# A change to a kernel

A Trainium2 kernel in raw Bass. Each change is traced through the code before it is run; then its result is given, and at the end why.

## The inputs

From the reference program:

~~~python
kernel_name = 'mk_macaron_d2_jaxref_r8_792da3'
~~~

The reference program's inputs, by name, type and shape:

~~~text
L0_attn_x: float32 [1, 2048, 128]
L0_attn_wq: float32 [128, 128]
L0_attn_wk: float32 [128, 128]
L0_attn_wv: float32 [128, 128]
L0_attn_wo: float32 [128, 128]
L0_attn_bo: float32 [128]
L0_ffn_Wr: float32 [8, 128]
L0_ffn_W1: float32 [8, 128, 512]
L0_ffn_b1: float32 [8, 512]
L0_ffn_Wo: float32 [512, 128]
L0_ffn_bo: float32 [128]
L0_ffn_gamma: float32 [128]
L0_ffn_beta: float32 [128]
L1_attn_W: float32 [384, 128]
L1_attn_b: float32 [384]
L1_ffn_W1: float32 [512, 128]
L1_ffn_b1: float32 [512]
L1_ffn_W2: float32 [128, 512]
L1_ffn_b2: float32 [128]
~~~

## The kernel

This version passes the check below. Parts that the changes do not touch are left out, as marked.

~~~python
from contextlib import ExitStack
import concourse.bass as bass
from concourse import mybir
F32 = mybir.dt.float32
BF16 = mybir.dt.bfloat16
F16 = mybir.dt.float16
I32 = mybir.dt.int32
ALU = mybir.AluOpType
ACT = mybir.ActivationFunctionType
AX = mybir.AxisListType
P = 128
T = 2048
D = 128
NB = T // P
CH = 512
NCH = T // CH
BPC = CH // P
H = 16
DH = D // H
G = 4
NG = H // G
SCALE = float(DH) ** -0.5
E = 8
HID = 512
HT = HID // P
# ... lines 26 to 34 stand in the diff
COLS = P // SLOT
MAX_ROW = TERMS * DH
MAX_PARTS = 2
MAX_UNIT = 16384.0
VW = 32
# ... lines 40 to 49 left out
    def wait(self):
        if self.count:
            self.engine.wait_ge(self.semaphore, self.count)
def macaron_layers(nc, x_in, wq, wk, wv, wo, bo, wr, w1, b1, wo2, bo2, gamma, beta,
# ... lines 54 to 57 left out
    def sb(name, shape, dt=F32):
        if name not in buffers:
            buffers[name] = stack.enter_context(nc.sbuf_tensor(name, shape, dt))
        return buffers[name]
    def sem(name):
        names[0] += 1
        return stack.enter_context(nc.semaphore(f"{name}_{names[0]}"))
    with stack:
        blk = stack.enter_context(nc.Block())
        psum = stack.enter_context(nc.psum_tensor("psum", [P, 8, CH], F32))
        x_res = sb("x_res", [P, NB, D])
        ident = sb("ident", [P, P])
        ident_bf = sb("ident_bf", [P, P], BF16)
        later_keys = sb("later_keys", [P, P], BF16)
        ones_mat = sb("ones_mat", [P, P])
        xn = sb("xn", [P, NB, D])
        xn_t = sb("xn_t", [P, T])
        hidden = sb("hidden", [P, 2, HT, CH])
        parts = sb("parts", [P, 8 * 2 * CH], F16)
        x_plus = sb("x_plus", [P, NB, D])
        q_slots = sb("q_slots", [P, NG, T], F16)
# ... lines 79 to 89 left out
        w1_parts = sb("w1_parts", [P, E, 2, HID], F16)
        w1_scale = sb("w1_scale", [P, 1])
        unscale = sb("unscale", [P, 1])
        b1_parts = sb("b1_parts", [P, HID], BF16)
        wo2_sb = sb("wo2_sb", [P, HT, D])
        bo2_bc = sb("bo2_bc", [P, D])
        gamma_half = sb("gamma_half", [P, D])
        beta_half = sb("beta_half", [P, D])
# ... lines 98 to 112 left out
        region_dram = nc.dram_tensor("expert_regions", [E * T, D], F32, kind="Internal").ap()
        sorted_dram = nc.dram_tensor("sorted_rows", [TILES * P, D], F32, kind="Internal").ap()
# ... lines 115 to 151 left out
        def norm_apply(dve, s, dst, src, b):
            return dve.tensor_scalar(dst[:, b, :], src[:, b, :], s.mean_var[:, b, 0:1], s.rstd[:, b:b + 1],
                                     ALU.subtract, ALU.mult)
        def bcast_blocks(tile2d, n):
            return tile2d[:, :].rearrange("p (a d) -> p a d", a=1).broadcast_to([P, n, D])
        class Norms:
            def __init__(self, name, order):
                self.ready, self.order = sem(name), order
                self.arrived = None
# ... lines 161 to 167 stand in the diff
                    own(dve.tensor_tensor(x_res[:, rows, :], x_plus[:, rows, :], x_res[:, rows, :], ALU.add))
                norm_stats(dve, own, scratch, x_res, chunk * BPC, BPC)
                norm_rstd(dve, own, scratch, 1e-5, chunk * BPC, BPC)
                for b in range(chunk * BPC, (chunk + 1) * BPC):
                    norm_apply(dve, scratch, xn, x_res, b).then_inc(self.ready, 1)
            PIECES = 6
            def make_piece(self, dve, own, scratch, chunk, piece):
# ... lines 175 to 186 left out
                else:
                    for b in range(b0 + 2 * (piece - 4), b0 + 2 * (piece - 3)):
                        norm_apply(dve, scratch, xn, x_res, b).then_inc(self.ready, 1)
        class Router:
# ... lines 191 to 193 left out
                self.top = sb("top", [P, BPC])
                self.tied = sb("tied", [P, BPC, E])
                self.onehot = sb("onehot", [P, NB, NPART, E], BF16)
                self.before = sb("before", [P, E], BF16)
                self.chunk_sum = sb("chunk_sum", [P, E])
                self.place_f = sb("place_f", [P, NB])
                self.place = sb("place", [P, NB], I32)
                self.onehot_ready, self.placed = sem("onehot_ready"), sem("placed")
            def turned_rows(self, n):
                return xn_t[:, (2 + n % 2) * CH:(3 + n % 2) * CH]
            def transposes(self, pe, bank, n):
                self.norms.wait(pe, self.order[n])
                for i in range(BPC):
                    last = pe.transpose(bank[:, i * P:(i + 1) * P], xn[:, self.order[n] * BPC + i, :], ident[:, :])
                return last
            def logits(self, pe, bank, n):
                for i in range(BPC):
                    last = pe.matmul(bank[:, i * E:(i + 1) * E], self.turned_rows(n)[:, i * P:(i + 1) * P], wr_t[:, :],
                                     start=True, stop=True)
                return last
            def ranks(self, pe, bank, n):
                pe.wait_ge(self.onehot_ready, n + 1)
                if n == 0:
                    pe.wait_ge(sorting_set, 9 + NPART)
                for i in range(BPC):
                    out_i = bank[:, i * E:(i + 1) * E]
                    pe.matmul(out_i, ones_bf[:, :], region_rows[:, :], start=True, stop=False)
                    if n:
                        pe.matmul(out_i, ones_bf[:, :], self.before[:, :], start=False, stop=False)
                    for j in range(i):
                        pe.matmul(out_i, ones_bf[:, :], self.onehot[:, n * BPC + j, 0, :], start=False, stop=False)
                    last = pe.matmul(out_i, earlier[:, :], self.onehot[:, n * BPC + i, 0, :], start=False, stop=True)
# ... lines 226 to 232 stand in the diff
                own.wait()
                own(dve.tensor_reduce(top[:, :], logit[:, :, :], axis=AX.X, op=ALU.max))
                own.wait()
                own(dve.tensor_tensor(tied[:, :, :], logit[:, :, :], per_block(top[:, :]), ALU.is_ge))
                own.wait()
                rank_b = rank[:, :].rearrange("p (a e) -> p a e", a=1).broadcast_to([P, BPC, E])
                own(dve.tensor_tensor(tied[:, :, :], tied[:, :, :], rank_b, ALU.mult))
# ... lines 240 to 247 stand in the diff
                return dve.tensor_tensor(self.tied[:, :, :], bank[:, 0:BPC * E].rearrange("p (b e) -> p b e", e=E),
                                         self.onehot[:, n * BPC:(n + 1) * BPC, 0, :], ALU.mult)
            def take_places(self, dve, own, n):
                blocks = slice(n * BPC, (n + 1) * BPC)
                own(dve.tensor_reduce(self.place_f[:, blocks], self.tied[:, :, :], axis=AX.X, op=ALU.add))
                own(dve.tensor_reduce(self.chunk_sum[:, :], self.onehot[:, blocks, 0, :].rearrange("p b e -> p e b"),
                                      axis=AX.X, op=ALU.add))
                own.wait()
                dve.tensor_copy(self.place[:, blocks], self.place_f[:, blocks]).then_inc(self.placed, 1)
                if n == 0:
                    own(dve.tensor_copy(self.before[:, :], self.chunk_sum[:, :]))
                else:
                    own(dve.tensor_tensor(self.before[:, :], self.before[:, :], self.chunk_sum[:, :], ALU.add))
                own.wait()
        class Projection:
            V_BANK = 3
            def __init__(self, w_qkv, biased, norms, order):
                self.w_qkv, self.biased, self.norms, self.order = w_qkv, biased, norms, order
                self.xnt_psum, self.xnt_ready = sem("xnt_psum"), sem("xnt_ready")
                self.proj_done, self.hi_ready, self.lo_ready = sem("proj_done"), sem("hi_ready"), sem("lo_ready")
# ... lines 268 to 277 left out
            def transposes(self, pe, n):
                self.norms.wait(pe, self.order[n])
                if n >= 2:
                    pe.wait_ge(self.xnt_ready, n)
                for i in range(BPC):
                    last = pe.transpose(self.t_bank(n)[:, i * P:(i + 1) * P], xn[:, self.order[n] * BPC + i, :], ident[:, :])
                last.then_inc(self.xnt_psum, 1)
# ... lines 285 to 299 left out
            def high_parts(self, act, n):
                act.wait_ge(self.xnt_psum, n + 1)
                act.copy(xn_t[:, n * CH:(n + 1) * CH], self.t_bank(n)).then_inc(self.xnt_ready, 1)
                for m in range(2):
                    act.wait_ge(self.proj_done, 2 * n + m + 1)
                    hi = self.parts_of(n, m)[:, 0, :]
# ... lines 306 to 332 left out
        def expert_layer(first, order, given, norms, next_norms, released=None, following=None):
            s1, s2 = NormScratch("norm"), NormScratch("norm_out")
            x_parts = parts[:, 0:4 * CH].rearrange("p (n r t) -> p n r t", n=2, r=2)
            logit = sb("logit", [P, BPC, E])
            top = sb("top", [P, BPC])
            tied = sb("tied", [P, BPC, E])
            onehot = sb("onehot", [P, NB, NPART, E], BF16)
            onehot_t = sb("onehot_t", [NPART * E, 2, CH], BF16)
# ... lines 341 to 345 left out
            xnt_psum, xhi_ready, xnt_ready = sem("xnt_psum"), sem("xhi_ready"), sem("xnt_ready")
            xlo_ready = sem("xlo_ready")
            logits_done, onehot_ready = sem("logits_done"), sem("onehot_ready")
            oht_psum, oht_ready = sem("oht_psum"), sem("oht_ready")
            mask_psum, mask_ready, xmask_ready = sem("mask_psum"), sem("mask_ready"), sem("xmask_ready")
            expert_mm, experts_done = sem("expert_mm"), sem("experts_done")
            gelu_done, down_done, y_ready = sem("gelu_done"), sem("down_done"), sem("y_ready")
# ... lines 353 to 434 left out
                def transposes(n):
                    norms.wait(pe, order[n])
                    if n >= 1:
                        pe.wait_ge(oht_ready, n)
                    for i in range(BPC):
                        last = pe.transpose(psum[:, PREP_BANK, i * P:(i + 1) * P], xn[:, order[n] * BPC + i, :], ident[:, :])
                    last.then_inc(xnt_psum, 1)
                def logits(n):
                    pe.wait_ge(xnt_ready, n + 1)
                    if first and n == 0:
                        pe.wait_ge(weights_on_dve, 2)
                    for i in range(BPC):
                        last = pe.matmul(psum[:, PREP_BANK, i * E:(i + 1) * E], xn_t[:, n * CH + i * P:n * CH + (i + 1) * P],
                                         wr_t[:, :], start=True, stop=True)
                    last.then_inc(logits_done, 1)
# ... lines 450 to 592 left out
                def gelus(n):
                    for t in range(HT):
                        act.wait_ge(experts_done, n * HT + t + 1)
                        if n >= 2:
                            act.wait_ge(down_done, n - 1)
                        act.activation(hidden[:, n % 2, t, :], psum[:, t, :], ACT.Gelu,
                                       scale=unscale[:, 0:1]).then_inc(gelu_done, 1)
# ... lines 600 to 662 left out
            def _(dve):
# ... lines 664 to 673 left out
                    def per_block(ap):
                        return ap.rearrange("p (b a) -> p b a", a=1).broadcast_to([P, BPC, E])
# ... lines 676 to 836 left out
                for k in range(NCH * E):
# ... lines 838 to 868 left out
                        other_weights_c()
                        qk_scales(0)
                    if first and n == 3 and e in (2, 4):
# ... lines 872 to 884 stand in the diff
            tiles_i = sb("tiles_i", [E, 2], I32)
            tiles_bf = sb("tiles_bf", [E, 1], BF16)
            first_tile = sb("first_tile", [E, 2])
            tile_shift = sb("tile_shift", [E, 1])
            shift_diag = sb("shift_diag", [E, E])
            from_first = sb("from_first", [E, TILES])
# ... lines 891 to 941 stand in the diff
                              for i in range(BPC)]
                    pe.wait_ge(lo_ready, n + 1)
                    for t in range(HT):
                        if n >= 1:
                            pe.wait_ge(gelu_done, HT * (n - 1) + t + 1)
                        pe.matmul(psum[:, t, :], b1_parts[:, t * P:(t + 1) * P],
                                  tile_experts[:, n * BPC:(n + 1) * BPC].rearrange("p (k a) -> p k a", a=1).broadcast_to(
                                      [P, BPC, P]), start=True, stop=False)
# ... lines 950 to 984 stand in the diff
                    act.wait_ge(sorted_psum, n + 1)
                    if n >= XBUFS:
# ... lines 987 to 1050 stand in the diff
                    own(dve.tensor_scalar(tiles_i[:, 1:2], tiles_i[:, 0:1], 7, None, ALU.arith_shift_right))
                    own.wait()
                    dve.tensor_copy(tiles_bf[:, :], tiles_i[:, 1:2]).then_inc(table_step, 1)
# ... lines 1054 to 1061 left out
                    dve.scalar_tensor_tensor(out=tile_choice[:, :], in0=tile_rank[0:E, :], scalar=first_tile[:, 1:2],
                                             in1=from_first[:, :], op0=ALU.is_lt, op1=ALU.mult).then_inc(table_step, 1)
                    dve.tensor_scalar(shift_diag[:, :], ident[0:E, 0:E], tile_shift[:, 0:1], float(-P), ALU.mult,
                                      ALU.mult).then_inc(table_step, 1)
                    dve.wait_ge(table_psum, 3)
                    own(dve.tensor_tensor(tile_f[:, :], shift_psum, tile_rank[0:1, :], ALU.add))
                    own.wait()
                    dve.tensor_scalar(tile_i[:, 1, :], tile_f[:, :], float(P), None, ALU.mult).then_inc(table_ready, 1)
                    own(dve.tensor_copy(tile_i[:, 0, :], expert_psum))
# ... lines 1071 to 1088 stand in the diff
                    dve.wait_ge(joined, n + 1)
                    dve.tensor_tensor(x_plus[:, lo:hi, :], psum[:, DOWN_BANK, :].rearrange("p (b d) -> p b d", d=D),
                                      x_plus[:, lo:hi, :], ALU.add).then_inc(y_ready, 1)
                    dve.wait_ge(y_ready, n + 1)
# ... lines 1093 to 1138 stand in the diff
            x_parts = parts[:, 0:4 * CH].rearrange("p (n r t) -> p n r t", n=2, r=2)
            up_done, relu_done, down_done = sem("up_done"), sem("relu_done"), sem("down_done")
            pool_pre, x_ready, stored = sem("pool_pre"), sem("x_ready"), sem("stored")
            @blk.tensor
            def _(pe):
                def features(n):
                    norms.wait(pe, order[n])
                    if n >= 2:
                        pe.wait_ge(lo_ready, n - 1)
                    for i in range(BPC):
                        last = pe.transpose(psum[:, 4 + n % 2, i * P:(i + 1) * P], xn[:, order[n] * BPC + i, :], ident[:, :])
                    last.then_inc(xnt_psum, 1)
                def down(n):
                    if n >= 2:
                        pe.wait_ge(x_ready, n - 1)
                    pe.wait_ge(relu_done, HT * (n + 1))
                    for i in range(BPC):
                        for t in range(HT):
                            last = pe.matmul(psum[:, 6 + n % 2, i * D:(i + 1) * D],
                                             hidden[:, n % 2, t, i * P:(i + 1) * P], tw2_t[:, t, :],
                                             start=(t == 0), stop=(t == HT - 1))
                    last.then_inc(down_done, 1)
                if released:
                    pe.wait_ge(*released)
                features(0)
                for n in range(NCH):
                    pe.wait_ge(lo_ready, n + 1)
                    for t in range(HT):
                        if n >= 1:
                            pe.wait_ge(relu_done, HT * (n - 1) + t + 1)
                        for xp in range(2):
                            last = pe.matmul(psum[:, t, :], tw1_t[:, t, :], x_parts[:, n % 2, xp, :],
                                             start=(xp == 0), stop=(xp == 1))
                        last.then_inc(up_done, 1)
                    if n + 1 < NCH:
                        features(n + 1)
                    elif following:
                        following.transposes(pe, 0)
                    if n >= 1:
                        down(n - 1)
                if following:
                    following.queries_keys(pe, 0)
                down(NCH - 1)
            @blk.scalar
            def _(act):
                def features(n):
                    act.wait_ge(xnt_psum, n + 1)
                    if n >= 2:
                        act.wait_ge(up_done, HT * (n - 1))
                    act.activation(x_parts[:, n % 2, 0, :], psum[:, 4 + n % 2, :], ACT.Copy,
                                   scale=X_SCALE).then_inc(hi_ready, 1)
                features(0)
                for n in range(NCH):
                    for t in range(HT):
                        act.wait_ge(up_done, n * HT + t + 1)
                        if n >= 2:
                            act.wait_ge(down_done, n - 1)
                        act.activation(hidden[:, n % 2, t, :], psum[:, t, :], ACT.Relu,
                                       bias=fb1_col[:, t:t + 1], scale=1.0 / X_SCALE).then_inc(relu_done, 1)
# ... lines 1198 to 1202 left out
            def _(pool):
                for n in range(NCH):
                    lo, hi = order[n] * BPC, (order[n] + 1) * BPC
                    norms.wait(pool, order[n])
# ... lines 1207 to 1209 left out
            def _(dve):
# ... lines 1211 to 1223 left out
                for n in range(NCH):
                    lo, hi = order[n] * BPC, (order[n] + 1) * BPC
# ... lines 1226 to 1238 left out
            def _(sp):
                if last_layer:
                    for n in range(NCH):
                        lo, hi = order[n] * BPC, (order[n] + 1) * BPC
# ... lines 1243 to 1296 left out
        def attention_layer(proj, layer, projected, given, next_norms, next_given, released, router=None):
# ... lines 1298 to 1321 left out
            S_BANKS, O_BANK, RING_BANKS, RING = 0, 4, 5, 3
# ... lines 1323 to 1528 left out
            def _(dve):
# ... lines 1530 to 1535 left out
                for turn, (items, (m_now, _, _, _)) in enumerate(zip(RING_ITEMS, PLAN)):
# ... lines 1537 to 1543 left out
                    for item in items:
# ... lines 1545 to 1548 left out
                        if kind == "scores":
                            s, i, kc, h0, heads = what
                            w = unit_width(s, i, kc)
                            dve.tensor_reduce(part_max[:, step_no[s] % 2, h0:h0 + heads, i, kc],
                                              psum[:, bank, 0:heads * w].rearrange("p (a k) -> p a k", a=heads),
                                              axis=AX.X, op=ALU.max).then_inc(ring_read, 1)
# ... lines 1555 to 1566 left out
                        elif kind == "project":
                            rows = x_res[:, what * BPC:(what + 1) * BPC, :]
# ... lines 1569 to 1584 left out
                        else:
                            (g, c), k = what, step_no[what]
                            rows = psum[:, bank, :].rearrange("p (b h w) -> p b h w", h=G, w=VW)
# ... lines 1588 to 1594 left out
                            if g == NG - 1 and not projected:
                                rows = slice(c * BPC, (c + 1) * BPC)
                                own(dve.tensor_tensor(x_res[:, rows, :], ctx[:, rows, :], x_res[:, rows, :], ALU.add))
                    for s in m_now:
# ... lines 1599 to 1602 left out
                        dve.tensor_reduce(neg_max[:, k % 2, :],
                                          part_max[:, k % 2, :, :, 0:s[1] + 1].rearrange("p h i c -> p (h i) c"),
                                          axis=AX.X, op=ALU.max, negate=True).then_inc(negmax_ready, 1)
# ... lines 1606 to 1614 left out
            def _(sp):
                def slots_of(n):
# ... lines 1617 to 1620 left out
                    for m in range(2):
                        sp.wait_ge(proj.lo_ready, 2 * n + m + 1)
# ... lines 1623 to 1625 left out
                    sp.wait_ge(parts_stored[n % 2], 16 * 2 * TERMS * (n // 2 + 1))
# ... lines 1627 to 1629 left out
                    if n == 0:
                        for h in range(G):
                            load_k_rows(sp, c, h).then_inc(q_landed[c], 16)
                for n in range(NCH - 1):
                    slots_of(n)
                for k, (g, c) in enumerate(STEPS):
                    if k == AHEAD:
                        slots_of(NCH - 1)
                    sp.wait_ge(ring_read, ring_no["max", STEPS[k]] + 1)
                    for r in range(MAX_PARTS):
                        sp.dma_start(q_slots[MAX_ROW + r::SLOT, g, c * CH:(c + 1) * CH],
                                     nm_parts[:, k % 2, r, :]).then_inc(negmax_landed[k % 4], 16)
                for i in range(4):
                    sp.wait_ge(negmax_landed[i], 16 * MAX_PARTS * len(STEPS[i::4]))
# ... lines 1644 to 1657 stand in the diff
        'L0_ffn_b1', 'L0_ffn_Wo', 'L0_ffn_bo', 'L0_ffn_gamma', 'L0_ffn_beta', 'L1_attn_W', 'L1_attn_b', 'L1_ffn_W1',
        'L1_ffn_b1', 'L1_ffn_W2', 'L1_ffn_b2']
_OUT_SHAPE = (1, T, D)
# ... lines 1661 to 1675 left out
~~~

## The check

Each version is built for the chip and then run in the instruction-level simulator with its race detector on. The run must end, and the outputs must be finite and agree with the reference within bounds. A version can fail by a data race, a semaphore race, a deadlock, NaN or inf, wrong values, a read of memory that it has not written, or a refusal by the build. The simulator fills memory that was never written with NaN and refuses most reads of bytes that still belong to an earlier tile.

## Change 1, to the kernel above

~~~diff
--- before.py
+++ after.py
@@ -26,9 +26,10 @@
 X_SCALE = 4096.0
 NEG = -1.0e30
 NPART = 3
-TILES = 24
+DENSE = 1
+TILES = 20
 TGROUPS = TILES // BPC
-assert TILES >= NB + E - 1
+assert TILES >= (NCH - DENSE) * BPC + E - 1
 TERMS = 3
 Q_PARTS, K_PARTS = (0, 1, 0), (0, 0, 1)
 SLOT = 32
@@ -161,7 +162,7 @@
             def wait(self, engine, chunk):
                 engine.wait_ge(self.ready, BPC * (self.order.index(chunk) + 1))
             def make(self, dve, own, scratch, chunk):
-                if self.arrived:
+                if self.arrived and chunk in self.arrived:
                     rows = slice(chunk * BPC, (chunk + 1) * BPC)
                     dve.wait_ge(self.arrived[chunk], 16 * BPC)
                     own.wait()
@@ -226,7 +227,7 @@
                 return last
             def take_logits(self, dve, bank):
                 return dve.tensor_copy(self.logit[:, :, :], bank[:, 0:BPC * E].rearrange("p (b e) -> p b e", e=E))
-            def choose(self, dve, own, n):
+            def choose(self, dve, own, n, copies=1):
                 def per_block(ap):
                     return ap.rearrange("p (b a) -> p b a", a=1).broadcast_to([P, BPC, E])
                 logit, top, tied = self.logit, self.top, self.tied
@@ -240,8 +241,9 @@
                 own.wait()
                 own(dve.tensor_reduce(top[:, :], tied[:, :, :], axis=AX.X, op=ALU.max))
                 own.wait()
-                own(dve.tensor_tensor(self.onehot[:, n * BPC:(n + 1) * BPC, 0, :], tied[:, :, :], per_block(top[:, :]),
-                                      ALU.is_equal))
+                for r in range(copies):
+                    own(dve.tensor_tensor(self.onehot[:, n * BPC:(n + 1) * BPC, r, :], tied[:, :, :],
+                                          per_block(top[:, :]), ALU.is_equal))
                 own.wait()
                 dve.sem_inc(self.onehot_ready, 1)
             def take_ranks(self, dve, bank, n):
@@ -872,13 +874,20 @@
                         qk_scales(e // 2)
                 finish(NCH - 1)
             return y_ready, NCH
-        def sorted_expert_layer(router, norms, next_norms, next_given, released):
+        def hybrid_expert_layer(router, norms, next_norms, next_given, released):
             s1, s2 = NormScratch("norm"), NormScratch("norm_out")
-            XBUFS = 3
+            XBUFS, AHEAD_E, NX = 3, 3, 4
             order, onehot, before, place_f, place = router.order, router.onehot, router.before, router.place_f, router.place
+            sorted_chunks, last = order[:NCH - DENSE], order[NCH - 1]
+            last_rows = slice(last * BPC, (last + 1) * BPC)
+            n_last = NCH - 1
             x_parts = parts[:, 0:2 * XBUFS * CH].rearrange("p (n r t) -> p n r t", n=XBUFS, r=2)
-            x_sorted = q_slots[:, :, :].rearrange("p g t -> p (g t)").bitcast(F32)[:, 0:TILES * D].rearrange(
-                "p (k d) -> p k d", d=D)
+            own_parts = parts[:, 6 * CH:8 * CH].rearrange("p (r t) -> p r t", r=2)
+            x_mask = parts[:, 8 * CH:16 * CH].rearrange("p (k r t) -> p k r t", k=NX, r=2)
+            slots = q_slots[:, :, :].rearrange("p g t -> p (g t)")
+            x_sorted = slots.bitcast(F32)[:, 0:TILES * D].rearrange("p (k d) -> p k d", d=D)
+            mask_sb = slots[:, 2 * TILES * D:2 * TILES * D + NX * CH].rearrange("p (k t) -> p k t", k=NX)
+            onehot_t = sb("onehot_t", [NPART * E, 2, CH], BF16)
             back_e = sb("back_e", [P, NB, E])
             back_f = sb("back_f", [P, NB])
             back = sb("back", [P, NB], I32)
@@ -891,51 +900,53 @@
             tile_choice = sb("tile_choice", [E, TILES])
             tile_f = sb("tile_f", [1, TILES])
             tile_i = sb("tile_i", [1, 2, TILES], I32)
-            T_BANKS, DOWN_BANK, LOGIT_BANK, RANK_BANK = 4, 6, 7, 6
-            xnt_psum, xnt_ready, logits_done = sem("xnt_psum"), sem("xnt_ready"), sem("logits_done")
-            ranked, counted = sem("ranked"), sem("counted")
+            T_BANKS, MASK_BANKS, DOWN_BANK, PREP_BANK = 4, 4, 6, 7
             table_psum, table_step, table_ready, back_ready = (
                 sem("table_psum"), sem("table_step"), sem("table_ready"), sem("back_ready"))
             scattered = sem("scattered")
             group_moved = [sem(f"group_moved{n}") for n in range(TGROUPS)]
             LANDED, STORED = 16 * BPC, 16 * BPC + 16
             sorted_psum, hi_ready, lo_ready = sem("sorted_psum"), sem("hi_ready"), sem("lo_ready")
+            last_on_pe, last_on_act = sem("last_on_pe"), sem("last_on_act")
+            TURNED_PE, LOGITS_PE, CHOICES_PE = 1, 2, 3
+            TURNED_ACT, CHOICES_ACT = 2, 3
+            mask_psum, mask_ready, xmask_ready, expert_mm = (
+                sem("mask_psum"), sem("mask_ready"), sem("xmask_ready"), sem("expert_mm"))
             experts_done, gelu_done, down_done = sem("experts_done"), sem("gelu_done"), sem("down_done")
             joined, y_ready, y_normed, y_scaled = sem("joined"), sem("y_ready"), sem("y_normed"), sem("y_scaled")
-            arrived = [sem(f"rows_arrived{c}") for c in range(NCH)]
+            arrived = {c: sem(f"rows_arrived{c}") for c in sorted_chunks}
             beta_added = sem("beta_added")
             next_norms.arrived = arrived
             def slots_of_group(n):
-                return (n % NCH) * BPC, (n % NCH + 1) * BPC
-            count_psum, first_psum, back_psum = psum[0:E, 0, 0:1], psum[0:E, 1, 0:1], psum[:, 7, 0:E]
+                c = last if n == TGROUPS else sorted_chunks[n % len(sorted_chunks)]
+                return c * BPC, (c + 1) * BPC
+            count_psum, first_psum, back_psum = psum[0:E, 0, 0:1], psum[0:E, 1, 0:1], psum[:, PREP_BANK, 0:E]
             expert_psum, shift_psum = psum[0:1, 2, 0:TILES], psum[0:1, 2, TILES:2 * TILES]
             choice_psum = psum[0:NPART * E, 2, 2 * TILES:3 * TILES]
             @blk.tensor
             def _(pe):
                 def tile_table():
-                    pe.wait_ge(counted, 1)
+                    pe.wait_ge(table_step, 1)
                     pe.matmul(count_psum, before[:, :], ones_bf[:, 0:1], start=True, stop=True).then_inc(table_psum, 1)
-                    pe.wait_ge(table_step, 1)
+                    pe.wait_ge(table_step, 2)
                     pe.matmul(first_psum, earlier[0:E, 0:E], tiles_bf[:, :], start=True,
                               stop=True).then_inc(table_psum, 1)
-                    pe.wait_ge(table_step, 2)
+                    pe.wait_ge(table_step, 3)
                     pe.matmul(expert_psum, expert_no[0:E, :], tile_choice[:, :], start=True, stop=True)
                     pe.matmul(shift_psum, tile_shift[:, :], tile_choice[:, :], start=True, stop=True)
                     pe.matmul(choice_psum, expert_rows[:, :], tile_choice[:, :], start=True,
                               stop=True).then_inc(table_psum, 1)
-                    pe.wait_ge(table_step, 3)
+                    pe.wait_ge(table_step, 4)
                     pe.matmul(back_psum, ones_mat[0:E, :], shift_diag[:, :], start=True, stop=True).then_inc(table_psum, 1)
                 def sorted_transposes(n):
                     pe.wait_ge(group_moved[n], LANDED)
-                    if n < 2:
-                        pe.wait_ge(xnt_ready, 1)
-                    else:
+                    if n >= 2:
                         pe.wait_ge(lo_ready, n - 1)
                     for i in range(BPC):
-                        last = pe.transpose(psum[:, T_BANKS + n % 2, i * P:(i + 1) * P], x_sorted[:, n * BPC + i, :],
-                                            ident[:, :])
-                    last.then_inc(sorted_psum, 1)
-                def experts(n):
+                        last_t = pe.transpose(psum[:, T_BANKS + n % 2, i * P:(i + 1) * P], x_sorted[:, n * BPC + i, :],
+                                              ident[:, :])
+                    last_t.then_inc(sorted_psum, 1)
+                def tiles(n):
                     if n == 0:
                         pe.wait_ge(table_ready, 2)
                     chosen = [pe.value_load(tile_i[0:1, 0, n * BPC + i:n * BPC + i + 1], min_val=0, max_val=E - 1)
@@ -950,35 +961,81 @@
                         for i in range(BPC):
                             for wp, xp in ((0, 0), (0, 1), (1, 0)):
                                 weights = w1_parts[:, bass.ds(chosen[i], 1), wp, t * P:(t + 1) * P]
-                                last = pe.matmul(psum[:, t, i * P:(i + 1) * P], weights.rearrange("p a i -> p (a i)"),
-                                                 x_parts[:, n % XBUFS, xp, i * P:(i + 1) * P], start=False,
-                                                 stop=(i, wp) == (BPC - 1, 1))
-                        last.then_inc(experts_done, 1)
+                                last_m = pe.matmul(psum[:, t, i * P:(i + 1) * P], weights.rearrange("p a i -> p (a i)"),
+                                                   x_parts[:, n % XBUFS, xp, i * P:(i + 1) * P], start=False,
+                                                   stop=(i, wp) == (BPC - 1, 1))
+                        last_m.then_inc(experts_done, 1)
+                def last_choices():
+                    pe.wait_ge(router.onehot_ready, NCH)
+                    bank = psum[0:NPART * E, PREP_BANK, 0:CH // 2].bitcast(BF16)
+                    for i in range(BPC):
+                        last_t = pe.transpose(bank[:, i * P:(i + 1) * P],
+                                              onehot[:, n_last * BPC + i, :, :].rearrange("p r e -> p (r e)"), ident_bf[:, :])
+                    last_t.then_inc(last_on_pe, 1)
+                def mask_of(e):
+                    if e >= 2:
+                        pe.wait_ge(mask_ready, e - 1)
+                    else:
+                        pe.wait_ge(lo_ready, TGROUPS)
+                    for i in range(BPC):
+                        last_m = pe.matmul(psum[:, MASK_BANKS + e % 2, i * P:(i + 1) * P],
+                                           onehot[:, n_last * BPC + i, 0, e:e + 1].broadcast_to([P, P]), ident_bf[:, :],
+                                           start=True, stop=True)
+                    last_m.then_inc(mask_psum, 1)
+                def masked_expert(e):
+                    pe.wait_ge(xmask_ready, e + 1)
+                    for t in range(HT):
+                        if e == 0:
+                            pe.wait_ge(gelu_done, HT * (TGROUPS - 1) + t + 1)
+                        for wp, xp in ((0, 0), (0, 1), (1, 0)):
+                            last_m = pe.matmul(psum[:, t, :], w1_parts[:, e, wp, t * P:(t + 1) * P],
+                                               x_mask[:, e % NX, xp, :], start=(e == 0 and (wp, xp) == (0, 0)),
+                                               stop=False)
+                    last_m.then_inc(expert_mm, 1)
+                def last_biases():
+                    pe.wait_ge(last_on_act, CHOICES_ACT)
+                    for t in range(HT):
+                        pe.matmul(psum[:, t, :], b1_parts[0:NPART * E, t * P:(t + 1) * P], onehot_t[:, 0, :],
+                                  start=False, stop=True).then_inc(experts_done, 1)
                 def down(n):
                     pe.wait_ge(gelu_done, HT * (n + 1))
                     if n >= 1:
                         pe.wait_ge(y_ready, n)
                     for i in range(BPC):
                         for t in range(HT):
-                            last = pe.matmul(psum[:, DOWN_BANK, i * D:(i + 1) * D],
-                                             hidden[:, n % 2, t, i * P:(i + 1) * P], wo2_sb[:, t, :],
-                                             start=(t == 0), stop=(t == HT - 1))
-                    last.then_inc(down_done, 1)
+                            last_m = pe.matmul(psum[:, DOWN_BANK, i * D:(i + 1) * D],
+                                               hidden[:, n % 2, t, i * P:(i + 1) * P], wo2_sb[:, t, :],
+                                               start=(t == 0), stop=(t == HT - 1))
+                    last_m.then_inc(down_done, 1)
                 pe.wait_ge(*released)
-                router.transposes(pe, psum[:, T_BANKS, :], NCH - 1).then_inc(xnt_psum, 1)
-                pe.wait_ge(xnt_ready, 1)
-                router.logits(pe, psum[:, LOGIT_BANK, :], NCH - 1).then_inc(logits_done, 1)
-                router.ranks(pe, psum[:, RANK_BANK, :], NCH - 1).then_inc(ranked, 1)
                 tile_table()
                 sorted_transposes(0)
-                sorted_transposes(1)
                 for n in range(TGROUPS):
-                    experts(n)
+                    tiles(n)
+                    if n == 0:
+                        sorted_transposes(1)
+                        pe.wait_ge(back_ready, 1)
+                        router.transposes(pe, psum[:, PREP_BANK, :], n_last).then_inc(last_on_pe, 1)
+                    if n == 1:
+                        pe.wait_ge(last_on_act, TURNED_ACT)
+                        router.logits(pe, psum[:, PREP_BANK, :], n_last).then_inc(last_on_pe, 1)
+                    if n == 2:
+                        last_choices()
                     if n + 2 < TGROUPS:
                         sorted_transposes(n + 2)
+                    if n == TGROUPS - 2:
+                        for e in range(AHEAD_E):
+                            mask_of(e)
                     if n >= 1:
                         down(n - 1)
-                down(TGROUPS - 1)
+                for e in range(E):
+                    if e + AHEAD_E < E:
+                        mask_of(e + AHEAD_E)
+                    masked_expert(e)
+                    if e == 2:
+                        down(TGROUPS - 1)
+                last_biases()
+                down(TGROUPS)
             @blk.scalar
             def _(act):
                 def high_part(n):
@@ -987,64 +1044,95 @@
                         act.wait_ge(experts_done, HT * (n - XBUFS + 1))
                     act.activation(x_parts[:, n % XBUFS, 0, :], psum[:, T_BANKS + n % 2, :], ACT.Copy,
                                    scale=X_SCALE).then_inc(hi_ready, 1)
-                act.wait_ge(xnt_psum, 1)
-                act.copy(router.turned_rows(NCH - 1), psum[:, T_BANKS, :]).then_inc(xnt_ready, 1)
-                high_part(0)
-                high_part(1)
-                for n in range(TGROUPS):
+                def last_turned():
+                    act.wait_ge(last_on_pe, TURNED_PE)
+                    act.activation(own_parts[:, 0, :], psum[:, PREP_BANK, :], ACT.Copy,
+                                   scale=X_SCALE).then_inc(last_on_act, 1)
+                    act.copy(router.turned_rows(n_last), psum[:, PREP_BANK, :]).then_inc(last_on_act, 1)
+                def last_choices():
+                    act.wait_ge(last_on_pe, CHOICES_PE)
+                    act.copy(onehot_t[:, 0, :], psum[0:NPART * E, PREP_BANK, 0:CH // 2].bitcast(BF16)).then_inc(last_on_act, 1)
+                def gelus(n):
                     for t in range(HT):
                         act.wait_ge(experts_done, n * HT + t + 1)
                         if n >= 2:
                             act.wait_ge(down_done, n - 1)
                         act.activation(hidden[:, n % 2, t, :], psum[:, t, :], ACT.Gelu,
                                        scale=unscale[:, 0:1]).then_inc(gelu_done, 1)
+                def mask_out(e):
+                    act.wait_ge(mask_psum, e + 1)
+                    if e >= NX:
+                        act.wait_ge(xmask_ready, e - NX + 1)
+                    act.copy(mask_sb[:, e % NX, :], psum[:, MASK_BANKS + e % 2, :]).then_inc(mask_ready, 1)
+                high_part(0)
+                for n in range(TGROUPS):
+                    gelus(n)
+                    if n == 0:
+                        high_part(1)
+                        last_turned()
+                    if n == 2:
+                        last_choices()
                     if n + 2 < TGROUPS:
                         high_part(n + 2)
+                    if n == TGROUPS - 2:
+                        for e in range(AHEAD_E):
+                            mask_out(e)
+                for e in range(AHEAD_E, E):
+                    mask_out(e)
+                gelus(TGROUPS)
             @blk.gpsimd
             def _(pool):
                 def join(n):
                     lo, hi = slots_of_group(n)
                     pool.wait_ge(group_moved[n], LANDED)
-                    if n >= NCH:
-                        pool.wait_ge(y_normed, n - NCH + 1)
+                    if n >= len(sorted_chunks):
+                        pool.wait_ge(y_normed, n - len(sorted_chunks) + 1)
                     pool.tensor_tensor(x_plus[:, lo:hi, :], x_sorted[:, n * BPC:(n + 1) * BPC, :], bcast_blocks(bo2_bc, BPC),
+                                       ALU.add).then_inc(joined, 1)
+                def join_last():
+                    pool.tensor_tensor(x_plus[:, last_rows, :], xn[:, last_rows, :], bcast_blocks(bo2_bc, BPC),
                                        ALU.add).then_inc(joined, 1)
                 def scale(n):
                     lo, hi = slots_of_group(n)
                     pool.wait_ge(y_normed, n + 1)
                     pool.tensor_tensor(xn[:, lo:hi, :], xn[:, lo:hi, :], bcast_blocks(gamma_half, BPC),
                                        ALU.mult).then_inc(y_scaled, 1)
-                for n in range(NCH):
-                    lo, hi = order[n] * BPC, (order[n] + 1) * BPC
-                    norms.wait(pool, order[n])
-                    pool.tensor_tensor(x_res[:, lo:hi, :], x_res[:, lo:hi, :], bcast_blocks(beta_half, BPC),
+                def add_beta(c):
+                    rows = slice(c * BPC, (c + 1) * BPC)
+                    norms.wait(pool, c)
+                    pool.tensor_tensor(x_res[:, rows, :], x_res[:, rows, :], bcast_blocks(beta_half, BPC),
                                        ALU.add).then_inc(beta_added, 1)
+                for n, c in enumerate(sorted_chunks):
                     pool.wait_ge(router.placed, n + 1)
                     for i in range(BPC):
                         b = n * BPC + i
                         pool.indirect_dma_start(out=region_dram, out_offset=bass.IndirectOffsetOnAxis(place[:, b:b + 1], 0),
-                                                in_=xn[:, lo + i, :], in_offset=None).then_inc(scattered, 16)
-                join(0)
-                join(1)
+                                                in_=xn[:, c * BPC + i, :], in_offset=None).then_inc(scattered, 16)
+                    add_beta(c)
+                add_beta(last)
+                for n in range(len(sorted_chunks)):
+                    join(n)
                 for n in range(TGROUPS):
                     scale(n)
-                    if n + 2 < TGROUPS:
-                        join(n + 2)
-                pool.wait_ge(back_ready, 1)
-                pool.wait_ge(beta_added, NCH)
+                    if n + len(sorted_chunks) < TGROUPS:
+                        join(n + len(sorted_chunks))
+                    elif n + len(sorted_chunks) == TGROUPS:
+                        join_last()
                 for n in range(TGROUPS):
                     pool.wait_ge(group_moved[n], STORED)
+                pool.wait_ge(back_ready, 2)
                 for c in next_norms.order:
-                    for i in range(BPC):
-                        b = order.index(c) * BPC + i
-                        pool.indirect_dma_start(out=x_plus[:, c * BPC + i, :], out_offset=None, in_=sorted_dram,
-                                                in_offset=bass.IndirectOffsetOnAxis(back[:, b:b + 1], 0)
-                                                ).then_inc(arrived[c], 16)
+                    if c in arrived:
+                        for i in range(BPC):
+                            b = order.index(c) * BPC + i
+                            pool.indirect_dma_start(out=x_plus[:, c * BPC + i, :], out_offset=None, in_=sorted_dram,
+                                                    in_offset=bass.IndirectOffsetOnAxis(back[:, b:b + 1], 0)
+                                                    ).then_inc(arrived[c], 16)
             @blk.vector
             def _(dve):
                 own = dve_chain.on(dve)
                 def tile_table():
-                    dve.sem_inc(counted, 1)
+                    dve.sem_inc(table_step, 1)
                     dve.wait_ge(table_psum, 1)
                     own(dve.tensor_scalar(tiles_i[:, 0:1], count_psum, float(P - 1), None, ALU.add))
                     own.wait()
@@ -1071,18 +1159,33 @@
                     own.wait()
                     dve.tensor_copy(tile_experts[0:NPART * E, :], choice_psum).then_inc(table_ready, 1)
                 def ways_back():
+                    blocks = (NCH - DENSE) * BPC
                     dve.wait_ge(table_psum, 4)
-                    own(dve.tensor_tensor(back_e[:, :, :], onehot[:, :, 0, :],
-                                          back_psum.rearrange("p (a e) -> p a e", a=1).broadcast_to([P, NB, E]), ALU.mult))
-                    own.wait()
-                    own(dve.tensor_reduce(back_f[:, :], back_e[:, :, :], axis=AX.X, op=ALU.add))
-                    own.wait()
-                    dve.tensor_tensor(back[:, :], back_f[:, :], place_f[:, :], ALU.add).then_inc(back_ready, 1)
+                    dve.tensor_tensor(back_e[:, 0:blocks, :], onehot[:, 0:blocks, 0, :],
+                                      back_psum.rearrange("p (a e) -> p a e", a=1).broadcast_to([P, blocks, E]),
+                                      ALU.mult).then_inc(back_ready, 1)
+                    dve.wait_ge(back_ready, 1)
+                    own(dve.tensor_reduce(back_f[:, 0:blocks], back_e[:, 0:blocks, :], axis=AX.X, op=ALU.add))
+                    own.wait()
+                    dve.tensor_tensor(back[:, 0:blocks], back_f[:, 0:blocks], place_f[:, 0:blocks],
+                                      ALU.add).then_inc(back_ready, 1)
                 def low_part(n):
                     dve.wait_ge(hi_ready, n + 1)
                     dve.scalar_tensor_tensor(out=x_parts[:, n % XBUFS, 1, :], in0=psum[:, T_BANKS + n % 2, :], scalar=X_SCALE,
                                              in1=x_parts[:, n % XBUFS, 0, :], op0=ALU.mult,
                                              op1=ALU.subtract).then_inc(lo_ready, 1)
+                def last_low_part():
+                    dve.wait_ge(last_on_act, TURNED_ACT)
+                    own(dve.scalar_tensor_tensor(out=own_parts[:, 1, :], in0=router.turned_rows(n_last), scalar=X_SCALE,
+                                                 in1=own_parts[:, 0, :], op0=ALU.mult, op1=ALU.subtract))
+                    own.wait()
+                def masked(e):
+                    dve.wait_ge(mask_ready, e + 1)
+                    if e >= NX:
+                        dve.wait_ge(expert_mm, e - NX + 1)
+                    dve.tensor_tensor(x_mask[:, e % NX, :, :], own_parts,
+                                      mask_sb[:, e % NX, :].rearrange("p (a t) -> p a t", a=1).broadcast_to([P, 2, CH]),
+                                      ALU.mult).then_inc(xmask_ready, 1)
                 def finish(n):
                     lo, hi = slots_of_group(n)
                     dve.wait_ge(down_done, n + 1)
@@ -1093,46 +1196,66 @@
                     norm_stats(dve, own, s2, x_plus, lo, BPC)
                     norm_rstd(dve, own, s2, 1e-12, lo, BPC)
                     if n == 0:
-                        dve.wait_ge(scattered, 16 * NB)
-                    if n >= NCH:
-                        dve.wait_ge(group_moved[n - NCH], STORED)
+                        dve.wait_ge(scattered, 16 * BPC * len(sorted_chunks))
+                    if len(sorted_chunks) <= n < TGROUPS:
+                        dve.wait_ge(group_moved[n - len(sorted_chunks)], STORED)
                     for b in range(lo, hi):
-                        last = norm_apply(dve, s2, xn, x_plus, b)
-                        if b < hi - 1:
-                            own(last)
-                    last.then_inc(y_normed, 1)
-                norms.make(dve, own, s1, order[NCH - 1])
-                dve.wait_ge(logits_done, 1)
-                own(router.take_logits(dve, psum[:, LOGIT_BANK, :]))
-                router.choose(dve, own, NCH - 1)
-                dve.wait_ge(ranked, 1)
-                own(router.take_ranks(dve, psum[:, RANK_BANK, :], NCH - 1))
-                own.wait()
-                router.take_places(dve, own, NCH - 1)
+                        apply = norm_apply(dve, s2, xn, x_plus, b)
+                        if b < hi - 1 or n == TGROUPS:
+                            own(apply)
+                    if n < TGROUPS:
+                        apply.then_inc(y_normed, 1)
+                    else:
+                        dve.wait_ge(beta_added, NCH)
+                        own.wait()
+                        own(dve.tensor_tensor(x_plus[:, lo:hi, :], xn[:, lo:hi, :], bcast_blocks(gamma_half, BPC), ALU.mult))
+                        own.wait()
+                        own(dve.tensor_tensor(x_res[:, lo:hi, :], x_plus[:, lo:hi, :], x_res[:, lo:hi, :], ALU.add))
                 tile_table()
                 ways_back()
+                norms.make(dve, own, s1, last)
                 low_part(0)
                 low_part(1)
-                for n in range(TGROUPS):
+                last_low_part()
+                for n in range(TGROUPS - 1):
                     if n + 2 < TGROUPS:
                         low_part(n + 2)
+                    if n == 0:
+                        dve.wait_ge(last_on_pe, LOGITS_PE)
+                        own(router.take_logits(dve, psum[:, PREP_BANK, :]))
+                        router.choose(dve, own, n_last, NPART)
+                    if n == TGROUPS - 2:
+                        for e in range(AHEAD_E):
+                            masked(e)
                     finish(n)
-                for c in next_norms.order[:next_given]:
+                for e in range(AHEAD_E, E - 1):
+                    masked(e)
+                finish(TGROUPS - 1)
+                masked(E - 1)
+                first_back = next_norms.order[0]
+                next_norms.make(dve, own, s1, first_back)
+                finish(TGROUPS)
+                for c in next_norms.order[1:next_given]:
                     next_norms.make(dve, own, s1, c)
             @blk.sync
             def _(sp):
+                def load(k, start):
+                    sp.dma_start(x_sorted[:, k, :], region_dram[bass.ds(start, P), :]).then_inc(group_moved[k // BPC], 16)
+                def start_of(k):
+                    return sp.value_load(tile_i[0:1, 1, k:k + 1], min_val=0, max_val=E * T - P)
                 sp.wait_ge(table_ready, 1)
-                for k in range(TILES):
-                    start = sp.value_load(tile_i[0:1, 1, k:k + 1], min_val=0, max_val=E * T - P)
-                    if k == 0:
-                        sp.wait_ge(scattered, 16 * NB)
-                    sp.dma_start(x_sorted[:, k, :], region_dram[bass.ds(start, P), :]).then_inc(group_moved[k // BPC], 16)
+                starts = [start_of(k) for k in range(BPC)]
+                sp.wait_ge(scattered, 16 * BPC * len(sorted_chunks))
+                for k, start in enumerate(starts):
+                    load(k, start)
+                for k in range(BPC, TILES):
+                    load(k, start_of(k))
                 for n in range(TGROUPS):
                     lo, hi = slots_of_group(n)
                     sp.wait_ge(y_scaled, n + 1)
                     sp.dma_start(sorted_dram[n * CH:(n + 1) * CH, :].rearrange("(k p) d -> p k d", p=P),
                                  xn[:, lo:hi, :]).then_inc(group_moved[n], 16)
-            return y_ready, TGROUPS
+            return y_ready, TGROUPS + 1
         def ternary_layer(last_layer, order, given, norms, next_norms, released, following=None):
             s1 = NormScratch("norm")
             xnt_psum, hi_ready, lo_ready = sem("xnt_psum"), sem("hi_ready"), sem("lo_ready")
@@ -1644,14 +1767,15 @@
             return ring_read, len(ring_no)
         UP, DOWN = (0, 1, 2, 3), (3, 2, 1, 0)
         TURNING = (0, 3, 1, 2)
-        orders = (UP, UP, DOWN, TURNING, TURNING, DOWN)
-        norms = [Norms(f"xn_ready{i}", order) for i, order in enumerate(orders)]
+        LATER = (3, 1, 0, 2)
+        orders = (UP, UP, DOWN, LATER, TURNING, DOWN)
+        norms = [Norms(f"xn_ready{i}", order) for i, order in enumerate((UP, UP, DOWN, LATER, LATER, DOWN))]
         projections = {1: Projection(w_qkv0, False, norms[1], orders[1]), 4: Projection(w_qkv1, True, norms[4], orders[4])}
         released = expert_layer(True, orders[0], 0, norms[0], norms[1], following=projections[1])
         router = Router(norms[2], orders[2])
         released = attention_layer(projections[1], 0, True, 3, norms[2], 3, released, router)
-        released = sorted_expert_layer(router, norms[2], norms[3], 1, released)
-        released = ternary_layer(False, orders[3], 1, norms[3], norms[4], released, projections[4])
+        released = hybrid_expert_layer(router, norms[2], norms[3], 2, released)
+        released = ternary_layer(False, orders[3], 2, norms[3], norms[4], released, projections[4])
         released = attention_layer(projections[4], 1, False, 3, norms[5], 3, released)
         ternary_layer(True, orders[5], 3, norms[5], None, released)
 _INS = ['L0_attn_x', 'L0_attn_wq', 'L0_attn_wk', 'L0_attn_wv', 'L0_attn_wo', 'L0_attn_bo', 'L0_ffn_Wr', 'L0_ffn_W1',
~~~

### Trace

1. Hunks in order.
 - Constants: `DENSE = 1`, `TILES = 20`, so TGROUPS = 5.
 - `Norms.make` tests `chunk in self.arrived`. `choose` gains `copies`.
 - The expert layer becomes hybrid: new views of `parts` and `q_slots`, `onehot_t`, masks in PSUM banks 4 and 5, bank 7 shared for preparation.
 - PE, ACT, Pool, DVE and SP programs are rewritten around `last_on_pe`, `last_on_act`, `mask_psum`, `mask_ready`, `xmask_ready`, `expert_mm`, `table_step`, `back_ready` and `arrived`.
 - The return value is TGROUPS + 1 = 6.
 - At the end: `LATER = (3, 1, 0, 2)`, ternary order LATER, `norms[4]` built with LATER while projection 4 keeps `orders[4]` = TURNING = (0, 3, 1, 2), and given = 2.

2. Views and sizes. With order DOWN = (3,2,1,0), `sorted_chunks` = (3,2,1), last = 0, n_last = 3. The tile need is 12 + 7 = 19, at most 20. `parts` has 16·CH columns: 0:6, 6:8 and 8:16 are disjoint and fit. `q_slots` has 8192 fp16 columns; `x_sorted` takes 5120 and the masks end at 7168. `onehot_t` has the shape already used by `expert_layer`. Space and aliasing close here.

3. Table. `table_step` now gets 1 from `sem_inc`, 2 from the `tiles_bf` copy, 3 from `tile_choice`, 4 from `shift_diag`; PE waits 1, 2, 3, 4. The `before` tile comes from `take_places`, which ends in `own.wait()`. Does bank 7 get overwritten while `back_psum` is read? PE has `pe.wait_ge(back_ready, 1)` before `router.transposes`, and that increment is on the multiply that reads it. Closed.

4. Bank 7, the later uses. Transposes give `last_on_pe` = 1. ACT reads the bank twice, giving `last_on_act` = 2. PE waits 2 before logits, then gives 2. DVE copies the logits out, `choose` waits on `own` and raises `onehot_ready` to 4, and PE `last_choices` waits for NCH = 4. Each writer follows the previous reader. `choose(..., NPART)` writes all three copies that the transpose reads.

5. Start of the tile loop. DVE makes norm chunk 0 before `low_part(0)`, so `norms.wait` for index 3 (16) is met. PE tiles(0) needs `lo_ready` 1; ACT `high_part(1)` follows gelus(0); PE issues `sorted_transposes(1)` right after tiles(0). DVE `last_low_part` waits for ACT's 2, which needs only the transposes. DVE n=0 waits LOGITS_PE, reached after tiles(1), which needs `lo_ready` 2, already given. No cycle.

6. Middle and end. At PE n=3, `mask_of(0)` waits `lo_ready` 5, given by DVE n=2 `low_part(4)`, fed by ACT n=2. Bank 4 or 5 is thus free. `mask_of(2)` waits `mask_ready` 1, which ACT gives after gelus(3); that needs `down_done` 2, already issued. `masked_expert(0)` waits `gelu_done` 16 + t + 1, and starts the bank with `start` true over all 512 columns. At e=2, `down(4)` waits `y_ready` 4, from DVE finish(3), which precedes masked(3). Masked(6) needs mask 6, issued at e=3, and `expert_mm` 3. Masked(7) needs `expert_mm` 4. `experts_done` ends at 20 + 4 = 24, matching gelus(5). These close.

7. Pool and DMA. Scatters total 16·12 = 192 and both waits use `16 * BPC * len(sorted_chunks)`. Joins 0 to 4 plus `join_last` give `joined` 6, the value finish(5) needs. `join_last` reads `xn` chunk 0, covered by `add_beta(last)` having waited 16. Group 3 reuses the slots of group 0 behind `y_normed` 1 and `group_moved[0]` STORED = 80. Gathers wait for all five stores and `back_ready` 2.
 The removed Pool wait on `beta_added`: does `make(3)` read `x_res` before beta is added? Pool issues every `add_beta` before any join. The Trainium skill's GPSIMD page says each core starts the next instruction only after finishing its share, so a `joined` increment, needing all cores, follows the beta adds. DVE waits `joined` in every finish before the make. Closed for those bytes. Chunk 0 has an explicit wait.

8. The layer returns 6, and `y_ready` gets an increment in each of finish 0 to 5. `next_norms.order[0]` = 3 and `order[1:2]` = (1,) are both in `arrived`, so given = 2 is satisfied. Chunk 0 in a later `make` skips the arrival through the new test.

9. Order tuples. Projection 4 is `Projection(w_qkv1, True, norms[4], orders[4])`, so its `self.order` is TURNING, and its first chunk is 0. `Projection.transposes(pe, 0)` runs `self.norms.wait(pe, self.order[n])`. `Norms.wait` is `engine.wait_ge(self.ready, BPC * (self.order.index(chunk) + 1))`, with the norms' own order LATER. `LATER.index(0)` = 2, so PE waits for `ready` ≥ 12. Before the change the norms' order was TURNING, index 0, and the wait was 4. Can 12 be reached at that place in the PE queue?

10. PE in `ternary_layer`, by hand:
 - n=0: up(0), features(1).
 - n=1: up(1), features(2), down(0).
 - n=2: up(2), features(3), down(1).
 - n=3: up(3), then `elif following: following.transposes(pe, 0)`, and only afterwards `down(n - 1)` = down(2).
 At the call, only down(0) and down(1) are issued. Under LATER these complete chunks 3 and 1. Twelve increments of `norms[4].ready` mean three chunks normalised, four blocks each.
 The DVE lines that make these norms are left out. However, their input is this layer's residual output, which needs each chunk's down product; the third chunk, 0, needs down(2). With two products available the count can reach only 8. Down(2) sits behind the wait for 12 on the same PE stream, whose matmuls keep program order.

11. Could another source raise the semaphore? `norms[4]` goes as `next_norms` only to this ternary layer; attention 4 receives `norms[5]` as next and runs after. `following` is projection 4, so the branch is taken. PE waits for DVE, and DVE waits for a `down_done` that PE has not issued. This holds on every schedule.

12. Weighing. The hybrid layer's waits and bank reuse close in the traced lines, so no earlier fault shows. The certain fault is in the following ternary layer: a wait for 12 ahead of down(2), with at most 8 available. The forecast is a deadlock with PE stuck in `following.transposes(pe, 0)`.

Verdict before the run: it deadlocks (chance of passing: 4 in 100).

### Result

The version deadlocked.

~~~text
DeadlockException: Deadlock detected!
simulate(): machine quiescent with 17 timeline(s) still parked — deadlock:
  Core 0: DVE waits for PE, PE waits for DVE.
  Core 0: DVE is stuck at I-14929 (TensorScalarPtr, kernel.py:1354): down_done_121 (Sem220) is 2 and must be >= 3. PE I-14661 (Matmult, kernel.py:1280) would add 1, but comes 20 instructions after I-14640, where PE is stuck; 1 more instruction would add to it.
  Core 0: PE is stuck at I-14640 (Matmult, kernel.py:285): xn_ready4_8 (Sem107) is 8 and must be >= 12. DVE I-1
~~~

## Trying a fix

Steps 9 to 11 found this fault. PE at I-14640 holds `xn_ready4_8` at 8 against 12, while DVE at I-14929 holds `down_done_121` at 2 against 3. The repair must issue `down(2)`, which completes chunk 0, before `following.transposes(pe, 0)`; that keeps both new orders.

~~~diff
--- before.py
+++ after.py
@@ -1296,9 +1296,8 @@
                     if n + 1 < NCH:
                         features(n + 1)
-                    elif following:
-                        following.transposes(pe, 0)
                     if n >= 1:
                         down(n - 1)
                 if following:
+                    following.transposes(pe, 0)
                     following.queries_keys(pe, 0)
                 down(NCH - 1)
~~~

`down(2)` needs `x_ready` 1 and `relu_done` 12, neither of which needs the projection. It raises `down_done` to 3, so DVE can likely normalise chunk 0 and bring the count to 12, as it reached 8 after two products. `queries_keys` still precedes `down(3)`, and no count changes. The left-out DVE order and a later fault in attention, where norms and projection orders still differ, remain the risks; a pass is likely. Chance of passing: 85 in 100.

The patched version passed the check.

The pass confirms that the count reaches 12 once `down(2)` is issued first, and that the left-out DVE order allows it. The patch cures the cycle and keeps LATER. It gives up only the transposes' place ahead of `down(2)`; they and `queries_keys` still precede `down(NCH - 1)`. The forecast's "likely" rested on left-out DVE lines. The patched version was not run on a chip.

## Why change 1 failed

The rule is in `Norms.wait`: it asks for `BPC * (self.order.index(chunk) + 1)`, an index in the norms' own order, while the chunk comes from the projection's order. In the first kernel both were TURNING, so the early call needed one finished chunk, and down(0) was already issued.

A chip would hang too (not run): the Trainium skill's debugging page names an unsatisfiable set of semaphore waits as a cause of hangs.

The trace in hindsight. The forecast was right. Steps 9, 10 and 11 decided it, and they hold. Step 10 noted that the DVE lines that raise `norms[4].ready` are left out; the message, with DVE stuck on `down_done`, and the pass of the patched version settle that doubt. The closures in steps 3 to 7 for the hybrid layer agree with a first run that got as far as the ternary layer, and with the patched version, which leaves that layer as it was and passed.

To carry over. When a change reorders the chunks that a norm semaphore counts but leaves a consumer's own order alone, recompute each of the consumer's waits from the new index, and check that no increment that a wait needs depends on work that the same engine issues only after that wait.
